# A change to a kernel

A Trainium2 kernel in raw Bass. Each change is traced through the code before it is run; then its result is given, and at the end why.

## The kernel

This version passes the check below. Parts that the changes do not touch are left out, as marked.

~~~python
from contextlib import ExitStack
import concourse.bass as bass
from concourse import mybir
P = 128
BANK = 512
F32 = mybir.dt.float32
I32 = mybir.dt.int32
U32 = mybir.dt.uint32
ALU = mybir.AluOpType
ACT = mybir.ActivationFunctionType
AX_X = mybir.AxisListType.X
WIN = 10
SPAN = 144
XWIN = 64
TPB = 16
BPS = 4
TPS = TPB * BPS
HT = 8
HPB = TPB // HT
HPS = TPS // HT
# ... lines 21 to 23 left out
TQ = TPB // 2
BPR = 2
QUADS = 4
QS = 32
CNT = 32
ONES = 32
SPLIT = 4
# ... lines 31 to 38 stand in the diff
PARTS = 2
LOW_BITS = 12
AR = 25
KB = 4
I16 = mybir.dt.int16
F32R = mybir.dt.float32r
def pe_tiles(rnd, k):
    first, some = sum(BY_PE[rnd][:k]), BY_PE[rnd][k]
    return [(first + j, sum(GT[:k + 1]) - some + j, HT * (k + 1) - some + j) for j in range(some)]
def gnn_program(nc, x, x_t, src_tiles, src_pe_rows, src_pe_cols, dst_rows, dst_tiles, ef_t, w1_diag, w2_io, w2_oi,
                ih_t, hh_t, gate_b, out):
    N, C = x.shape
    NSUP = dst_rows.shape[0]
# ... lines 52 to 56 left out
    CA = C + 1
    EDGE_TILES = 3125
    NBLK = NSUP * BPS
    NR = NBLK // BPR
    TPR = TPB * BPR
    NT = NSUP * TPS
    PAIRS = NSUP // 2
    PROWS = XWIN + HA
    GROUP = TQ * WIN
    Q = N // QUADS
    KP = N // (KB * AR)
    RP = 125
    RJ = Q // RP
    ROUNDS = 2
    JW = BANK // P
    STEPS = [(RP * j, RP * min(JW, RJ - j), j, min(JW, RJ - j)) for j in range(0, RJ, JW)]
# ... lines 73 to 81 left out
    def ring(rnd, i, par):
        whole = rnd * NSUP + par
        return whole % 2, i + (whole // 2 + 1)
# ... lines 85 to 88 left out
    def landed(rnd, i, par, b, half):
        buf, _ = ring(rnd, i, par)
# ... lines 91 to 93 left out
        first = pool_tiles(rnd, 0, b, half) - usual if par == 0 else 0
        last = pool_tiles(rnd, NSUP - 1, b, half) - usual if isinstance(i, int) and i == PAIRS else 0
        return i * (16 * usual) + 16 * (earlier + usual + first + last)
    def keys_use(rnd, i, par):
        buf, use = ring(rnd, i, par)
        return use - sum(ring(r, 0, 0)[0] == buf for r in range(rnd + 1))
# ... lines 100 to 102 left out
    def pe_total(rnd):
        return (NSUP - 1) * sum(sum(BY_PE[r]) for r in range(rnd))
    def pe_count(rnd, s, n):
        return pe_total(rnd) + (s - 1) * sum(BY_PE[rnd]) + n
    def pe_slot(rnd, par, n):
        return ((par + 1) * sum(BY_PE[rnd]) + n) % 2
# ... lines 109 to 111 left out
    low_d = nc.dram_tensor("low_d", [NR, BPR], F32, kind="Internal").ap()
# ... lines 113 to 115 left out
    shift_d = nc.dram_tensor("shift_d", [TQ, NR, 2 * BPR], F32, kind="Internal").ap()
    with ExitStack() as ctx:
        def sb(name, shape, dt=F32):
            return ctx.enter_context(nc.sbuf_tensor(name, shape, dt))
        def ps(name, shape):
            return ctx.enter_context(nc.psum_tensor(name, shape, F32))
        def sem(name):
            return ctx.enter_context(nc.semaphore(name))
# ... lines 124 to 128 left out
        bias = sb("bias", [P, 6])
        bias_rz = sb("bias_rz", [P, 2])
        spread_of = sb("spread_of", [P, QUADS])
        ident = sb("ident", [P, P])
        iota = sb("iota", [P, SPAN])
        lane = sb("lane", [GROUP, 1])
# ... lines 135 to 152 stand in the diff
        xg = sb("xg", [P, 2, TPS, CA])
        rel = sb("rel", [P, NT])
        fan = sb("fan", [P, 2, HT, CA, WIN])
        shared = sb("shared", [P, max(CA * BPS * TQ * WIN, 8 * GW + QUADS * RJ * C)])
        pev = shared[:, 0:CA * BPS * TQ * WIN].rearrange("p (i t n) -> p i t n", i=CA, n=WIN)
# ... lines 158 to 160 left out
        place = sb("place", [GROUP, 2 * BPS, SPAN])
        acc_all = sb("acc_all", [P, N + SPAN])
        acc = acc_all[0:CNT + C, :]
# ... lines 164 to 166 left out
        rel_x = sb("rel_x", [P, 1])
        h_xt = sb("h_xt", [HA, P])
        prod_x = sb("prod_x", [P, C, C])
        msg_x = sb("msg_x", [P, CNT + C])
        hot_x = sb("hot_x", [P, XWIN])
# ... lines 172 to 182 stand in the diff
        deg = counts[0:ONES + 1, 0:GW]
        share = counts[0:ONES + 1, GW:GW + NS * P].rearrange("k (c p) -> k c p", c=NS)
        spare = shared[:]
# ... lines 186 to 198 stand in the diff
                              for m in range(4))
        rows = spare[0:RP, 8 * GW:8 * GW + QUADS * RJ * C].rearrange(
            "p (q j c) -> p q j c", q=QUADS, j=RJ)
        cent = fan[:].rearrange("p k a b c -> p (k a b c)")[0:RP, 0:QUADS * RJ * C].rearrange(
            "p (q j c) -> p q j c", q=QUADS, j=RJ)
        ps_all = ps("ps_all", [P, 8 * BANK])
        ps_p = [ps_all[:, b * BANK:(b + 1) * BANK] for b in (0, 1)]
        ps_h = ps_all[:, 2 * BANK:3 * BANK]
        ps_g = [ps_all[:, b * BANK:b * BANK + AR * C] for b in (3, 6)]
        ps_agg = ps_all[:, 4 * BANK:5 * BANK]
        ps_x = ps_all[:, 4 * BANK:5 * BANK]
# ... lines 210 to 216 stand in the diff
        def ps_window(b, bank=5):
            return ps_all[:, bank * BANK + (b % 2) * SPAN:bank * BANK + (b % 2 + 1) * SPAN]
        s_net = sem("s_net")
        s_gru = sem("s_gru")
        s_dst = sem("s_dst")
# ... lines 222 to 230 left out
        s_iota = sem("s_iota")
        s_ident = sem("s_ident")
        s_tab = sem("s_tab")
# ... lines 234 to 239 left out
        s_xg = [[[sem(f"s_xg{k}_{b}_{f}") for f in range(HPB)] for b in range(BPS)] for k in range(2)]
        s_src = sem("s_src")
        s_key = sem("s_key")
        s_key_d = sem("s_key_d")
        s_keys = [sem(f"s_keys{k}") for k in range(2)]
# ... lines 245 to 250 stand in the diff
        s_xg_pe = sem("s_xg_pe")
        s_h = sem("s_h")
        s_relu = sem("s_relu")
        s_h_out = [sem(f"s_h_out{k}") for k in range(2)]
        s_h_in = [sem(f"s_h_in{k}") for k in range(2)]
# ... lines 256 to 301 left out
        def node_rows(table, c):
            off, w, _, jn = STEPS[c]
            return table.rearrange("(q n) c -> q n c", q=QUADS)[:, off:off + w, :].rearrange(
                "q (p j) c -> p q (j c)", j=jn)
        def step_rows(t, c):
            _, _, j, jn = STEPS[c]
# ... lines 308 to 314 left out
        def for_supers(eng, emit, many=1):
            first = 1 + (PAIRS - 1) % many
# ... lines 317 to 324 left out
        def is_first(i, par):
            return isinstance(i, int) and i == 0 and par == 0
        def is_last(i):
            return isinstance(i, int) and i == PAIRS
# ... lines 329 to 335 left out
        def wait_pos(eng, s, value):
            if not (isinstance(value, int) and value <= 0):
                eng.wait_ge(s, value)
        @block.sync
        def _(sp):
            for rnd in range(ROUNDS):
                def emit(i, par, rnd=rnd):
                    sup = 2 * i + par
                    done = rnd * NSUP + sup - 1
                    buf, _ = ring(rnd, i, par)
                    wait_pos(sp, s_super, done)
                    sp.dma_start(idx[:, buf, :], src_tiles[bass.ds(sup * P, P), :]).then_inc(s_idx[buf], 16)
                    if is_first(i, par) and rnd == 0:
                        sp.wait_ge(s_dst_nat, 16)
                    if rnd == 0:
                        wait_pos(sp, s_h, done * HPS)
                        sp.dma_start(ef[:, buf], ef_t[bass.ds(sup, 1)].rearrange("a r k e -> r (a k) e")).then_inc(
                            s_ef[buf], 16)
                    if is_first(i, par) and rnd == 0:
                        sp.dma_start(src_row.bitcast(I32), src_pe_rows).then_inc(s_src, 16)
                        sp.dma_start(src_col.bitcast(I32), src_pe_cols).then_inc(s_src, 16)
                        sp.dma_start(nodes_f[0],
                                     x.rearrange("(p n) c -> p (n c)", p=KP)).then_inc(s_node, 16)
                        sp.wait_ge(s_key, 1)
# ... lines 360 to 365 stand in the diff
                    if rnd == 0 and not is_first(i, par):
                        sp.wait_ge(s_relu, sup * HPS)
                        sp.dma_start(h_d[bass.ds(sup - 1, 1)].rearrange("a p w -> p (a w)"),
                                     h_sb[:, 1 - buf].rearrange("p t k -> p (t k)")).then_inc(s_h_out[1 - buf], 16)
                    if rnd > 0:
                        if is_first(i, par):
                            sp.wait_ge(s_h_out[0], 16 * (PAIRS + 1))
                            sp.wait_ge(s_h_out[1], 16 * PAIRS)
                        sp.wait_ge(s_p, done * QPS)
                        if isinstance(i, int) and i == 0 and par == 1:
                            sp.wait_ge(s_parts, rnd + 1)
                        sp.dma_start(h_sb[:, buf].rearrange("p t k -> p (t k)"),
                                     h_d[bass.ds(sup, 1)].rearrange("a p w -> p (a w)")).then_inc(s_h_in[buf], 16)
                    if is_first(i, par) and rnd > 0:
                        sp.wait_ge(s_g, pe_total(rnd))
                        sp.wait_ge(s_table, 16 * NS * rnd)
                        sp.dma_start(nodes_f[1],
                                     table2.rearrange("(p n) c -> p (n c)", p=KP)).then_inc(s_node, 16)
                for_supers(sp, emit)
                if rnd == 0:
                    for q in range(QUADS):
                        lo = QS * q + C
                        sp.dma_start(mh[lo:lo + C, 0:Q], x_t[:, q * Q:(q + 1) * Q]).then_inc(s_mh, 16)
                    sp.wait_ge(s_relu, NSUP * HPS)
                    last_buf, _ = ring(0, PAIRS, 0)
                    sp.dma_start(h_d[NSUP - 1], h_sb[:, last_buf].rearrange("p t k -> p (t k)")).then_inc(s_h_out[last_buf], 16)
                    sp.wait_ge(s_end, 1)
                    sp.dma_start(deg_d.unsqueeze(0), acc[CNT:CNT + 1, 0:N]).then_inc(s_deg_d, 16)
                    sp.wait_ge(s_deg_d, 16)
                    for q in range(QUADS):
                        whole = (NS - 1) * GW
                        sp.dma_start(deg[q * 8:q * 8 + NS - 1, :],
                                     deg_d[q * Q:q * Q + whole].rearrange("(c w) -> c w", w=GW)).then_inc(s_deg, 16)
                        sp.dma_start(deg[q * 8 + NS - 1:q * 8 + NS, 0:Q - whole],
                                     deg_d[q * Q + whole:(q + 1) * Q].unsqueeze(0)).then_inc(s_deg, 16)
            sp.wait_ge(s_super, ROUNDS * NSUP - 1)
            sp.wait_ge(s_p, (ROUNDS * NSUP - 1) * QPS)
            for c in range(NS):
                sp.dma_start(step_rows(xrows, c), node_rows(x, c)).then_inc(s_xrows, 16)
            sp.wait_ge(s_y, 1)
            for c in range(SPLIT):
                sp.dma_start(node_rows(out, c), step_rows(rows, c)).then_inc(s_out, 16)
            sp.wait_ge(s_out, 16 * NS)
            sp.wait_ge(s_table, 16 * NS * (ROUNDS - 1))
        @block.gpsimd
        def _(pool):
            pool.iota(lane[0:WIN, :], [[1, 1]], base=0, channel_multiplier=1,
# ... lines 413 to 419 stand in the diff
            pool.affine_select(out=ident[:], in_=ident[:], compare_op=ALU.not_equal, fill=1.0, base=0,
                               pattern=[[-1, P]], channel_multiplier=1).then_inc(s_ident, 1)
            for rnd in range(ROUNDS):
                rows_of = x if rnd == 0 else table2
                if rnd > 0:
                    pool.wait_ge(s_table, 16 * NS * rnd)
                def emit(i, par, rnd=rnd, rows_of=rows_of):
                    sup = 2 * i + par
                    buf, use = ring(rnd, i, par)
                    pool.wait_ge(s_idx[buf], 16 * use)
                    wait_pos(pool, s_super, rnd * NSUP + sup - 1)
                    for b in range(BPS):
                        for half in range(HPB):
                            behind = 2 * (b * HPB + half - LEAD + 1)
                            if not (rnd == 0 and isinstance(i, int) and i == 0):
                                wait_pos(pool, s_p, (rnd * NSUP + sup) * QPS + behind)
                                pool.nop(nofuse=True)
                            for at in pool_places(rnd, sup, b, half):
# ... lines 438 to 449 left out
                if rnd == ROUNDS - 1:
                    pool.wait_ge(s_rstd, 1)
                    pool.tensor_tensor(rows[:, :, SPLIT * JW:], cent[:, :, SPLIT * JW:],
                                       stat[:, 0, :, SPLIT * JW:].unsqueeze(3).to_broadcast(
                                           [RP, QUADS, RJ - SPLIT * JW, C]), ALU.mult).then_inc(s_y_pool, 1)
                if rnd < ROUNDS - 1:
# ... lines 456 to 459 left out
                    pool.memset(acc[:, N:N + SPAN], 0.0).then_inc(s_zero, 1)
        @block.scalar
        def _(act):
            act.wait_ge(s_idx[0], 16)
            act.dma_start(dst_nat[0:NR, :], dst_rows.rearrange("s (b e) -> (s b) e", e=TPR * P)).then_inc(s_dst_nat, 16)
            act.wait_ge(s_fill, FILLED_NET)
            act.dma_start(w1_sb[:], w1_diag).then_inc(s_net, 16)
            for j in range(2):
                act.dma_start(w2s[j * XWIN:j * XWIN + HA, :, j * C:(j + 1) * C], w2_io).then_inc(s_net, 16)
            act.dma_start(w2_sb[:], w2_oi).then_inc(s_net, 16)
            act.wait_ge(s_iota, 1)
            for t in range(1, TQ):
                act.dma_start(lane[t * WIN:(t + 1) * WIN, :], lane[0:WIN, :]).then_inc(s_lane, 16)
            act.wait_ge(s_dst_nat, 16)
            act.dma_start(dst_sb, dst_tiles).then_inc(s_dst, 16)
            act.wait_ge(s_base, 1)
            act.dma_start(base_d, base[:]).then_inc(s_base_d, 16)
            act.dma_start(low_d, low_less[:]).then_inc(s_base_d, 16)
# ... lines 478 to 484 stand in the diff
            act.dma_start(meta_d.rearrange("k (r b) -> r k b", b=BPR), meta_w[:]).then_inc(s_meta_w, 16)
            act.wait_ge(s_meta_w, 32)
            act.dma_start(meta[0:1, 0:2 * NBLK], meta_d.rearrange("k n -> (k n)").unsqueeze(0)).then_inc(s_meta, 16)
            for t in range(TQ):
                act.dma_start(slot_of[t * WIN:(t + 1) * WIN, :],
                              shift_d[t].rearrange("r g -> (r g)").unsqueeze(0)
                              .to_broadcast([WIN, NSUP * 2 * BPS])).then_inc(s_slot, 16)
            act.wait_ge(s_fill, FILLED_GRU)
            for q in range(QUADS):
# ... lines 494 to 497 left out
                act.dma_start(bias[h_of, :], gate_b).then_inc(s_gru, 16)
            def relu(sup, buf, k):
                act.wait_ge(s_h, sup * HPS + k + 1)
                act.activation(h_sb[:, buf, k * HT:(k + 1) * HT, :].rearrange("p t k -> p (t k)"),
                               ps_h[:, 0:HT * HA], ACT.Relu).then_inc(s_relu, 1)
            def keep_products(rnd, quad, b, k, times=1):
                ci = CA if rnd == 0 else C
                act.wait_ge(s_p, quad + 1)
                bank = ps_p[k % 2][0:PROWS, 0:2 * CA * WIN].rearrange(
                    "p (u i n) -> p u i n", u=2, i=CA)[:, :, 0:ci, :]
                at = b * TQ + 2 * k
                act.copy(pev[0:PROWS, 0:ci, at:at + 2, :].rearrange("p i u n -> p u i n"),
# ... lines 510 to 513 left out
                act.copy(agg_sb[:, 0:kinds, :].rearrange("p k g -> p (k g)"),
                         ps_agg[:, 0:kinds * GROUP]).then_inc(s_agg_sb, 1)
            def keep_turned(rnd, sup):
                kinds = 2 if rnd == 0 else 1
                act.wait_ge(s_turn, sup + 1)
# ... lines 519 to 524 stand in the diff
                    last = act.copy(mh[QS * q:QS * q + C, off:off + w],
                                    acc[0:C, q * Q + off:q * Q + off + w])
                last.then_inc(s_pack, 1)
            def to_rows(rnd, c):
                k = rnd * NS + c + 1
# ... lines 530 to 534 left out
                act.wait_ge(s_rows, rnd * NS + c + 1)
                act.activation(step_rows(rows, c), step_rows(cent, c), ACT.Square).then_inc(s_sq, 1)
            for k in range(HPS):
                relu(0, 0, k)
            act.wait_ge(s_iota, 2)
# ... lines 540 to 550 stand in the diff
                            if not is_empty(i, par, b * HPB + half):
                                after = halves_done(i, par, b * HPB + half) - 1
                                for k in range(half * QPB // HPB, (half + 1) * QPB // HPB):
                                    ends = (k + 1) % (QPB // HPB) == 0
                                    keep_products(rnd, sup * QPS + b * QPB + k, b, k,
                                                  times=1 + ends * after * (QPB // HPB))
                            if b == 1 and half == 1 and not is_first(i, par):
                                keep_turned(rnd, sup - 1)
                            if rnd == 0 and not is_last(i):
# ... lines 560 to 565 stand in the diff
                act.wait_ge(s_gru, 16 * GRU_LOADS)
                act.activation(warm[:], bias[:, 0:1], ACT.Sigmoid)
                act.wait_ge(s_end, rnd + 1)
                pack(rnd, 0)
                pack(rnd, 1)
                for c, (off, w, _, _) in enumerate(STEPS):
# ... lines 572 to 575 left out
                    act.activation(r_q[:, c % 2, 0:w], ps_all[:, R_BANK:R_BANK + w], ACT.Sigmoid,
                                   bias=bias_rz[:, 0:1])
                    act.activation(z_q[:, c % 2, 0:w], ps_all[:, Z_BANK:Z_BANK + w], ACT.Sigmoid,
                                   bias=bias_rz[:, 1:2]).then_inc(s_rz, 1)
# ... lines 580 to 582 left out
                    act.activation(n_q[:, c % 2, 0:w], t_q[:, c % 2, 0:w], ACT.Tanh,
                                   bias=bias[:, 2:3]).then_inc(s_n, 1)
# ... lines 585 to 590 left out
            act.activation(stat[:, 1], stat[:, 0], ACT.Sqrt, bias=eps[0:RP, :],
                           scale=1.0 / C).then_inc(s_sd, 1)
# ... lines 593 to 596 left out
        def _(pe):
            pe.wait_ge(s_net, 16 * NET_LOADS)
            def hidden(rnd, i, par, sup, k):
                buf, use = ring(rnd, i, par)
                if k == 0:
                    pe.wait_ge(s_ef[buf], 16 * use)
                wait_pos(pe, s_relu, sup * HPS + k)
                pe.matmul(ps_h[:, 0:HT * HA], ef[:, buf, k, :], w1_sb[:],
                          start=True, stop=True).then_inc(s_h, 1)
            def gather_rows(rnd, par, s, k):
                for j, (n, _, _) in enumerate(pe_tiles(rnd, k)):
                    count, slot = pe_count(rnd, s, n), pe_slot(rnd, par, n)
                    pe.wait_ge(s_src_hot, count + 1)
# ... lines 610 to 616 stand in the diff
                cols = (CA if rnd == 0 else C) * WIN
                pe.wait_ge(s_fan, sup * HPS + b * HPB + half + 1)
                for k in range(half * QPB // HPB, (half + 1) * QPB // HPB):
                    quad = sup * QPS + b * QPB + k
                    wait_pos(pe, s_pev, quad - 1)
                    for u in range(2):
                        for j in range(2):
                            t = 2 * j + u
                            last = pe.matmul(
                                ps_p[k % 2][j * XWIN:j * XWIN + HA, u * CA * WIN:u * CA * WIN + cols],
# ... lines 627 to 629 left out
                    ends = (k + 1) % (QPB // HPB) == 0
                    last.then_inc(s_p, 1 + ends * after * (QPB // HPB))
            def aggregate(rnd, sup):
                pe.wait_ge(s_pev, (sup + 1) * QPS)
                pe.wait_ge(s_super, sup + 1)
                for i in range(C):
                    for b in range(BPS):
                        last = pe.matmul(ps_agg[b * 2 * C:(b + 1) * 2 * C, 0:GROUP], w2s[0:PROWS, i, :],
                                         pev[0:PROWS, i, b * TQ:(b + 1) * TQ, :].rearrange("p t n -> p (t n)"),
                                         start=(i == 0), stop=(i == C - 1))
                if rnd == 0:
                    for b in range(BPS):
                        last = pe.matmul(ps_agg[b * 2 * C:(b + 1) * 2 * C, GROUP:2 * GROUP], pick[0:PROWS, :],
                                         pev[0:PROWS, C, b * TQ:(b + 1) * TQ, :].rearrange("p t n -> p (t n)"),
                                         start=True, stop=True)
                last.then_inc(s_agg, 1)
            def turn(rnd, sup):
                pe.wait_ge(s_agg_sb, sup + 1)
                for kind in range(2 if rnd == 0 else 1):
                    lo = 2 * GROUP + kind * P
                    last = pe.matmul(ps_agg[0:GROUP, lo:lo + P], agg_sb[:, kind, :], ident[:],
                                     start=True, stop=True)
                last.then_inc(s_turn, 1)
            def scatter(rnd, sup, pair, bank=5):
# ... lines 654 to 658 left out
                for b in (2 * pair, 2 * pair + 1):
                    for j in range(2):
                        last = pe.matmul(ps_window(b, bank)[0:rows_out, :], agg_t[:, 2 * b + j, 0:rows_out],
                                         place[:, 2 * b + j, :], start=(j == 0), stop=(j == 1))
                last.then_inc(s_sc, 1)
# ... lines 664 to 672 left out
            for rnd in range(ROUNDS):
                if rnd > 0:
                    pe.wait_ge(s_rows, NS * rnd)
                def emit(i, par, rnd=rnd):
                    s = 2 * i + par
                    sup = rnd * NSUP + s
                    buf, _ = ring(rnd, i, par)
                    if rnd == 0:
                        pe.wait_ge(s_relu, (sup + 1) * HPS)
# ... lines 682 to 725 left out
                pe.wait_ge(s_picked, pe_total(rnd + 1))
                scatter(rnd, rnd * NSUP + NSUP - 1, 1, bank=6)
                pe.wait_ge(s_gru, 16 * GRU_LOADS)
                pe.wait_ge(s_relu, NSUP * HPS)
                pe.wait_ge(s_agg_t, (rnd + 1) * NSUP)
                def transposes(c):
                    off, w, _, jn = STEPS[c]
# ... lines 733 to 735 left out
                    for j in range(jn):
                        col = TR_BANK0 + (c % 2) * BANK + j * P
                        nodes = mh[:, off:off + w].rearrange("c (p j) -> c j p", j=jn)[:, j, :]
                        last = pe.matmul(ps_all[0:RP, col:col + P], nodes,
                                         (ident if rnd < ROUNDS - 1 else center)[:], start=True, stop=True)
                    last.then_inc(s_tr, 1)
# ... lines 742 to 769 left out
        def _(dve):
            links = [0]
            def link(ins):
                links[0] += 1
                ins.then_inc(s_link, 1)
                dve.wait_ge(s_link, links[0])
# ... lines 776 to 783 left out
            for j in range(2):
                dve.memset(pick[j * XWIN + HID:j * XWIN + HA, j * C:(j + 1) * C], 1.0)
# ... lines 786 to 788 left out
            dve.memset(xg[:, :, :, C:CA], 1.0)
            dve.memset(agg_t[:], 0.0)
            dve.wait_ge(s_dst_nat, 16)
            by_tile = dst_nat[0:NR, :].rearrange("s (t e) -> s t e", t=TPR)
            dve.tensor_reduce(lo_hi[:, 0, :], by_tile, AX_X, ALU.min).then_inc(s_tab, 1)
            dve.tensor_reduce(lo_hi[:, 1, :], by_tile, AX_X, ALU.max).then_inc(s_tab, 1)
            dve.wait_ge(s_tab, 2)
            def by_block(t):
                return t.rearrange("s (b t) -> s b t", b=BPR)
            dve.tensor_reduce(low[:], by_block(lo_hi[:, 0, :]), AX_X, ALU.min).then_inc(s_tab, 1)
            dve.wait_ge(s_tab, 3)
# ... lines 800 to 808 stand in the diff
            link(dve.scalar_tensor_tensor(out=base[:], in0=shift[:], scalar=float(SPAN - WIN) + 0.5, in1=base[:],
                                          op0=ALU.is_ge, op1=ALU.mult))
            link(dve.tensor_tensor(base[:], lo_hi[:, 0, :], base[:], ALU.subtract))
            dve.drain().then_inc(s_base, 1)
            for j in range(2):
# ... lines 814 to 831 stand in the diff
            def key_of(key, src, whole):
                link(dve.tensor_scalar(whole.bitcast(I32), src.bitcast(I32), 0.5, 1.0 / AR, ALU.add, ALU.mult))
                link(dve.tensor_scalar(key, whole.bitcast(I32), float(AR), None, ALU.mult))
                link(dve.tensor_tensor(whole, src.bitcast(I32), key, ALU.subtract))
                link(dve.tensor_scalar(whole, whole, 0.0, float(AR), ALU.is_lt, ALU.mult))
                link(dve.tensor_tensor(key, key, whole, ALU.subtract))
            def split_nodes(rnd):
                dve.wait_ge(s_node, 16 * (rnd + 1))
                for lo in range(0, KB * AR * C, BANK):
                    w = min(BANK, KB * AR * C - lo)
                    whole, upper = nodes_f[rnd][:, lo:lo + w], upper_f[rnd][:, 0:w]
                    link(dve.tensor_scalar(upper.bitcast(U32), whole.bitcast(U32), LOW_BITS, LOW_BITS,
                                           ALU.logical_shift_right, ALU.logical_shift_left))
                    dve.tensor_copy(nodes_part[0][:, lo:lo + w], upper)
                    link(dve.tensor_tensor(nodes_part[1][:, lo:lo + w], whole, upper, ALU.subtract))
                dve.drain().then_inc(s_parts, 1)
            key_of(key_row, src_row, whole_row)
# ... lines 849 to 854 left out
            def relative(lo, hi):
# ... lines 856 to 859 left out
                at, more = cut(rel), prod_x[:].rearrange("p a b -> p (a b)")[:, 0:(hi - lo) * TPB]
                dve.tensor_tensor(at, cut(dst_sb), cut(base_b), ALU.subtract)
                link(dve.tensor_tensor(in_tiles(more), in_tiles(cut(base_b)),
                                       low_b[:, lo:hi].unsqueeze(2).to_broadcast([P, hi - lo, TPB]), ALU.subtract))
                link(dve.scalar_tensor_tensor(out=more, in0=at, scalar=float(WIN) - 0.5, in1=more,
                                              op0=ALU.is_ge, op1=ALU.mult))
                link(dve.tensor_tensor(at, at, more, ALU.add))
            relative(0, AHEAD)
            dve.wait_ge(s_meta, 16)
            dve.tensor_reduce(meta[0:1, 2 * NBLK:2 * NBLK + NSUP],
                              meta[0:1, NBLK:2 * NBLK].rearrange("a (s b) -> a s b", b=BPS), AX_X,
                              ALU.max).then_inc(s_more, 1)
            dve.wait_ge(s_more, 1)
            dve.wait_ge(s_slot, 16 * TQ)
# ... lines 874 to 881 stand in the diff
            sums_x = dve.alloc_register("sums_x")
            dve.reg_mov(sums_x, 0)
            start_x = dve.alloc_register("start_x")
            near = iota_ps[:, 0:WIN].unsqueeze(1).to_broadcast([P, HT, WIN])
            def one_hot(s, b, half, times=1):
                col = s * TPS + (b * TPB + half * HT)
                dve.tensor_tensor(hot[:, half], near,
                                  rel[:, bass.ds(col, HT)].unsqueeze(2).to_broadcast([P, HT, WIN]),
                                  ALU.is_equal).then_inc(s_hot, times)
            def spread(rnd, i, par, sup, b, half):
                buf, _ = ring(rnd, i, par)
                at = b * TPB + half * HT
                ci = CA if rnd == 0 else C
                dve.wait_ge(s_hot, sup * HPS + b * HPB + half + 1)
                wait_pos(dve, s_p, sup * QPS + (b * HPB + half - 1) * (QPB // HPB))
                dve.wait_ge(s_xg[buf][b][half], landed(rnd, i, par, b, half))
                if not is_first(i, par):
                    dve.wait_ge(s_xg_pe, pe_count(rnd, 2 * i + par, sum(BY_PE[rnd][:b * HPB + half + 1])))
                dve.tensor_tensor(fan[:, half, :, 0:ci, :],
                                  xg[:, buf, at:at + HT, 0:ci].unsqueeze(3).to_broadcast([P, HT, ci, WIN]),
                                  hot[:, half].unsqueeze(2).to_broadcast([P, HT, ci, WIN]),
                                  ALU.mult).then_inc(s_fan, halves_done(i, par, b * HPB + half))
            def rows_hot(rnd, s):
                wait_pos(dve, s_picked, pe_count(rnd, s, 0))
# ... lines 906 to 938 stand in the diff
                                  slot_of[:, bass.ds(s * 2 * BPS, 2 * BPS)].unsqueeze(2).to_broadcast(
                                      [GROUP, 2 * BPS, SPAN]),
                                  ALU.is_equal).then_inc(s_place, 1)
            def add_windows(rnd, s, sup, pair):
                rows_out = CNT + C if rnd == 0 else C
                for b in (2 * pair, 2 * pair + 1):
# ... lines 945 to 948 left out
                    window = acc[0:rows_out, bass.ds(start, SPAN)]
                    dve.tensor_tensor(window, window, ps_window(b)[0:rows_out, :], ALU.add).then_inc(s_add, 1)
            for rnd in range(ROUNDS):
# ... lines 952 to 954 left out
                def emit(i, par, rnd=rnd):
                    s = 2 * i + par
                    sup = rnd * NSUP + s
                    buf, _ = ring(rnd, i, par)
                    for b in range(BPS):
                        for half in range(HPB):
                            k = b * HPB + half
                            if not is_empty(i, par, k):
                                spread(rnd, i, par, sup, b, half)
                            if k + 1 < HPS:
                                if not is_empty(i, par, k + 1):
                                    one_hot(s, (k + 1) // HPB, (k + 1) % HPB, halves_done(i, par, k + 1))
                            elif not is_last(i):
# ... lines 968 to 989 stand in the diff
                                    relative(lo, min(NBLK, lo + CHUNK))
                            if not is_first(i, par):
                                if b == 1 and half == 0:
                                    places(s - 1, sup - 1)
# ... lines 994 to 1000 stand in the diff
                                          min_val=0, max_val=N // XWIN + 1)
                    with dve.If(more > 0):
                        if rnd == 0:
                            dve.wait_ge(s_relu, (sup + 1) * HPS)
# ... lines 1005 to 1008 left out
                        with dve.Fori(0, BPS) as b:
                            n_x = dve.value_load(meta[0:1, bass.ds(s * BPS + b + NBLK, 1)],
                                                 min_val=0, max_val=N // XWIN + 1)
                            with dve.If(n_x > 0):
                                start = dve.value_load(meta[0:1, bass.ds(s * BPS + b, 1)],
                                                       min_val=0, max_val=N)
                                with dve.Fori(0, TPB) as t:
# ... lines 1016 to 1018 left out
                                    dve.tensor_copy(x_x[:], xg[:, buf, bass.ds(b * TPB + t, 1), 0:C].rearrange(
# ... lines 1020 to 1049 left out
                if rnd == 0:
                    dve.wait_ge(s_h, NSUP * HPS)
# ... lines 1052 to 1058 left out
                last = rnd * NSUP + NSUP - 1
# ... lines 1060 to 1063 left out
                for b in range(BPS):
                    if b % 2 == 0:
                        dve.wait_ge(s_sc, 2 * last + b // 2 + 1)
                    wait_pos(dve, s_add, last * BPS + b)
                    window = acc[0:rows_out, bass.ds(starts[b], SPAN)]
                    dve.tensor_tensor(window, window, ps_window(b, 5 if b < 2 else 6)[0:rows_out, :],
                                      ALU.add).then_inc(s_add, 1)
                dve.drain().then_inc(s_end, 1)
                def mean(c):
                    off, w, _, _ = STEPS[c]
# ... lines 1074 to 1078 left out
                def before_n(c):
# ... lines 1080 to 1085 left out
                    dve.tensor_tensor(t, t, ps_all[:, IN_BANK:IN_BANK + w], ALU.add).then_inc(s_pre, 1)
                def new_h(c):
                    off, w, _, _ = STEPS[c]
# ... lines 1089 to 1092 left out
                    dve.tensor_tensor(h, n, t, ALU.add).then_inc(s_new, 1)
                def residual(c):
                    dve.wait_ge(s_tr, rnd * NS + c + 1)
                    dve.tensor_tensor(step_rows(cent, c), step_bank(c), step_rows(xrows, c), ALU.add).then_inc(s_rows, 1)
                def deviation(c):
                    _, _, j, jn = STEPS[c]
                    dve.wait_ge(s_sq, c + 1)
                    dve.tensor_reduce(stat[:, 0, :, j:j + jn], step_rows(rows, c), AX_X, ALU.add).then_inc(s_var, 1)
                if rnd == 0:
                    dve.wait_ge(s_gru, 16 * GRU_LOADS)
                    dve.wait_ge(s_mh, 16 * QUADS)
# ... lines 1104 to 1116 left out
                    dve.wait_ge(s_deg, 16 * 2 * QUADS)
# ... lines 1118 to 1137 left out
            dve.reciprocal(stat[:, 0], stat[:, 1]).then_inc(s_rstd, 1)
# ... lines 1139 to 1142 left out
def kernel(x, src, dst, edge_attr_13, L0_gnn_fnet_w1, L0_gnn_fnet_b1, L0_gnn_fnet_w2, L0_gnn_fnet_b2,
# ... lines 1144 to 1149 left out
    N, C = x.shape
# ... lines 1151 to 1154 left out
    NSUP = -(-E // SE)
# ... lines 1156 to 1193 left out
~~~

## The check

Each version is built for the chip and then run in the instruction-level simulator with its race detector on. The run must end, and the outputs must be finite and agree with the reference within bounds. A version can fail by a data race, a semaphore race, a deadlock, NaN or inf, wrong values, a read of memory that it has not written, or a refusal by the build. The simulator fills memory that was never written with NaN and refuses most reads of bytes that still belong to an earlier tile.

## Change 1, to the kernel above

~~~diff
--- before.py
+++ after.py
@@ -31,8 +31,9 @@
 AHEAD = 2 * BPS
 CHUNK = 12
 LN_EPS = 1e-5
-BY_PE = ((2, 3, 2, 2, 3, 2, 3, 2), (3, 3, 2, 2, 3, 2, 3, 2))
+BY_PE = ((3, 3, 2, 3, 3, 2, 3, 2), (3, 3, 3, 3, 3, 2, 3, 2))
 LEAD = 3
+LATE, EARLY = 0, 2
 PE_PAIRS = 7
 GT = [max(r[k] for r in BY_PE) for k in range(HPS)]
 TG = sum(GT)
@@ -135,18 +136,13 @@
         eps = sb("eps", [P, 1])
         center = sb("center", [P, P])
         warm = sb("warm", [P, 1])
-        lo_hi = sb("lo_hi", [NR, 2, TPR])
         low = sb("low", [NR, BPR])
         low_less = sb("low_less", [NR, BPR])
         base = sb("base", [NR, TPR])
         shift = sb("shift", [NR, TPR])
-        over = sb("over", [NR, TPR])
-        far = sb("far", [NR, TPR])
-        far_i = sb("far_i", [NR, TPR], I32)
         perm = sb("perm", [NR, TQ, 2 * BPR])
         meta_w = sb("meta_w", [NR, 2, BPR], I32)
         meta = sb("meta", [1, 2 * NBLK + NSUP], I32)
-        low_b = sb("low_b", [P, NBLK])
         idx = sb("idx", [P, 2, TPS], I32)
         ef = sb("ef", [EFR, 2, HPS, P])
         h_sb = sb("h_sb", [P, 2, TPS, HA])
@@ -172,11 +168,18 @@
         keys = sb("keys", [P, 2, TG * P], I16)
         at_pe = sb("at_pe", [P, NSUP * TG])
         parts = sb("parts", [P, PARTS, KB, AR * C], F32R)
-        src_hot = sb("src_hot", [P, 2, max(GT), KB, P], F32R)
+        src_hot = sb("src_hot", [P, 2, KB, max(GT) * P], F32R)
+        neg_key = sb("neg_key", [P, KB])
         at_hot = sb("at_hot", [P, TG, AR])
-        picked = sb("picked", [P, 2, C, AR])
-        stat = sb("stat", [RP, 2, QUADS, RJ])
+        picked = sb("picked", [P, 3, C, AR])
+        stat_all = sb("stat_all", [P, 2, QUADS, RJ])
         dst_nat = acc_all[:, 0:TPR * P].bitcast(I32)
+        rest = acc_all[0:NR, (2 * TPR + 32) * P:(2 * TPR + 32) * P + 5 * TPR]
+        lo_hi = rest[:, 0:2 * TPR].rearrange("s (k t) -> s k t", k=2)
+        over, far = (rest[:, m * TPR:(m + 1) * TPR] for m in (2, 3))
+        far_i = rest[:, 4 * TPR:5 * TPR].bitcast(I32)
+        stat = stat_all[0:RP]
+        low_b = stat_all[:].rearrange("p k q j -> p (k q j)")[:, 0:NBLK]
         base_b = mh[:]
         dst_sb = rel[:].bitcast(I32)
         counts = ef[:].rearrange("r a k e -> r (a k e)")
@@ -186,13 +189,13 @@
         h_flat = h_sb[:, 0].rearrange("p t k -> p (t k)")
         xrows = h_flat[0:RP, 0:QUADS * RJ * C].rearrange(
             "p (q j c) -> p q j c", q=QUADS, j=RJ)
-        src_row, whole_row = (spare[0:NSUP, m * TG * P:(m + 1) * TG * P] for m in range(2))
+        src_row, whole_row = spare[0:NSUP, 0:TG * P], acc_all[0:NSUP, 0:TG * P]
         stages = (acc_all[0:KP, TPR * P:], h_flat[0:KP, :])
         nodes_f = [t[:, 0:KB * AR * C] for t in stages]
         upper_f = [t[:, KB * AR * C:KB * AR * C + BANK] for t in stages]
         nodes_part = [parts[0:KP, m].rearrange("p k w -> p (k w)") for m in range(PARTS)]
         key_row, src_col, key_col = (acc_all[0:p, (TPR + m) * P:(TPR + m) * P + w] for p, m, w in
-                                     ((NSUP, 20, TG * P), (P, 42, NSUP * TG), (P, 52, NSUP * TG)))
+                                     ((NSUP, 20, TG * P), (P, 44, NSUP * TG), (P, 54, NSUP * TG)))
         whole_col = at_pe[:]
         key_out = src_row.bitcast(I16)[:, 0:TG * P]
         r_q, z_q, t_q, n_q = (spare[:, m * 2 * GW:(m + 1) * 2 * GW].rearrange("p (k w) -> p k w", k=2)
@@ -210,7 +213,6 @@
         iota_ps = ps_all[:, 7 * BANK:7 * BANK + SPAN]
         hot = ps_all[:, 7 * BANK + SPAN:7 * BANK + SPAN + 2 * HT * WIN].rearrange(
             "p (k t n) -> p k t n", k=2, n=WIN)
-        iota_key = ps_all[:, 7 * BANK + 480:7 * BANK + 480 + KB]
         R_BANK, Z_BANK, IN_BANK, HN_BANK, TR_BANK0 = (BANK * b for b in range(5))
         ps_inv = ps_all[:, 6 * BANK:7 * BANK]
         I_N, R, Z, H_N = range(4)
@@ -245,6 +247,7 @@
         s_node = sem("s_node")
         s_parts = sem("s_parts")
         s_at_hot = sem("s_at_hot")
+        s_src_far = sem("s_src_far")
         s_src_hot = sem("s_src_hot")
         s_g = sem("s_g")
         s_picked = sem("s_picked")
@@ -360,6 +363,7 @@
                         sp.dma_start(key_d, key_out).then_inc(s_key_d, 16)
                         sp.wait_ge(s_key_d, 16)
                     if not is_last(i):
+                        wait_pos(sp, s_src_hot, pe_total(rnd) if is_first(i, par) else pe_count(rnd, sup, 0))
                         sp.dma_start(keys[:, 1 - buf, :],
                                      key_d[bass.ds(sup + 1, 1), :].to_broadcast([P, TG * P])).then_inc(
                                          s_keys[1 - buf], 16)
@@ -413,7 +417,7 @@
                       allow_small_or_imprecise_dtypes=True).then_inc(s_iota, 1)
             pool.iota(iota[:], [[1, SPAN]], base=0, channel_multiplier=0,
                       allow_small_or_imprecise_dtypes=True).then_inc(s_iota, 1)
-            pool.iota(picked[:, 0, 0, 0:KB], [[AR, KB]], base=0, channel_multiplier=AR * KB,
+            pool.iota(neg_key[:], [[-AR, KB]], base=0, channel_multiplier=-AR * KB,
                       allow_small_or_imprecise_dtypes=True).then_inc(s_iota, 1)
             pool.memset(ident[:], 0.0)
             pool.drain()
@@ -478,7 +482,7 @@
             act.wait_ge(s_base_d, 32)
             act.dma_start(base_b, base_d.rearrange("r t -> (r t)").unsqueeze(0)
                           .to_broadcast([P, NT])).then_inc(s_base_b, 16)
-            act.dma_start(low_b[:], low_d.rearrange("r t -> (r t)").unsqueeze(0)
+            act.dma_start(low_b, low_d.rearrange("r t -> (r t)").unsqueeze(0)
                           .to_broadcast([P, NBLK])).then_inc(s_base_b, 16)
             act.wait_ge(s_tab, 11)
             act.dma_start(shift_d.rearrange("t r g -> r t g"), perm[:]).then_inc(s_meta_w, 16)
@@ -519,6 +523,21 @@
                 act.copy(agg_t[:].rearrange("p g (a k c) -> p g a k c", a=3, k=1)[:, :, 0:2 * kinds - 1:2, 0, :],
                          ps_agg[0:GROUP, 2 * GROUP:2 * GROUP + kinds * P].rearrange(
                              "p (k g c) -> p g k c", k=kinds, c=C)).then_inc(s_agg_t, 1)
+            def src_hots(rnd, i, par, s, k):
+                buf, use = ring(rnd, i, par)
+                first, some = sum(GT[:k + 1]) - BY_PE[rnd][k], BY_PE[rnd][k]
+                if k == 0:
+                    act.wait_ge(s_keys[buf], 16 * keys_use(rnd, i, par))
+                if k > 1:
+                    act.wait_ge(s_g, pe_count(rnd, s, sum(BY_PE[rnd][:k - 1])))
+                else:
+                    wait_pos(act, s_g, pe_count(rnd, s, 0) - (1 - k) * (0 if isinstance(s, int) and s == 1 else BY_PE[rnd][HPS - 1]))
+                for kb in range(KB):
+                    act.activation(src_hot[:, k % 2, kb, 0:some * P], keys[:, buf, first * P:(first + some) * P],
+                                   ACT.Abs, bias=neg_key[:, kb:kb + 1]).then_inc(s_src_far, 1)
+                act.wait_ge(s_src_far, KB * (HPS * (rnd * (NSUP - 1) + s - 1) + k + 1))
+                hot_of = src_hot[:, k % 2, :, 0:some * P]
+                act.activation(hot_of, hot_of.bitcast(F32), ACT.Relu, bias=1.0, scale=-1.0).then_inc(s_src_hot, some)
             def pack(rnd, c):
                 off, w, _, _ = STEPS[c]
                 for q in range(QUADS - 1):
@@ -540,11 +559,14 @@
             act.wait_ge(s_parts, 1)
             act.copy(acc_all[0:CNT + C, :], iota[0:CNT + C, 0:1].to_broadcast([CNT + C, N + SPAN])).then_inc(s_acc, 1)
             act.wait_ge(s_key_d, 16)
+            act.wait_ge(s_iota, 3)
             for rnd in range(ROUNDS):
                 def emit(i, par, rnd=rnd):
                     sup = rnd * NSUP + 2 * i + par
                     buf, _ = ring(rnd, i, par)
                     for b in range(BPS):
+                        if b == 0 and not is_last(i):
+                            src_hots(rnd, i + par, 1 - par, 2 * i + par + 1, 0)
                         if b == 0 and not is_first(i, par):
                             keep_agg(rnd, sup - 1)
                         for half in range(HPB):
@@ -560,6 +582,8 @@
                                 if b == 0 and half == 0:
                                     wait_pos(act, s_h_out[1 - buf], 16 * (i + par))
                                 relu(sup + 1, 1 - buf, b * HPB + half)
+                            if not is_last(i) and b * HPB + half + 1 < HPS:
+                                src_hots(rnd, i + par, 1 - par, 2 * i + par + 1, b * HPB + half + 1)
                 for_supers(act, emit)
                 keep_agg(rnd, rnd * NSUP + NSUP - 1)
                 keep_turned(rnd, rnd * NSUP + NSUP - 1)
@@ -610,7 +634,7 @@
                     wait_pos(pe, s_picked, count - 1)
                     for kb in range(KB):
                         for m in range(PARTS):
-                            last = pe.matmul(ps_g[slot], src_hot[0:KP, k % 2, j, kb, :], parts[0:KP, m, kb, :],
+                            last = pe.matmul(ps_g[slot], src_hot[0:KP, k % 2, kb, j * P:(j + 1) * P], parts[0:KP, m, kb, :],
                                              start=(kb == 0 and m == 0), stop=(kb == KB - 1 and m == PARTS - 1))
                     last.then_inc(s_g, 1)
             def products(rnd, sup, buf, b, half, after):
@@ -800,9 +824,9 @@
             low_t = low[:].unsqueeze(2).to_broadcast([NR, BPR, TPB])
             dve.tensor_tensor(by_block(shift[:]), by_block(lo_hi[:, 0, :]), low_t,
                               ALU.subtract).then_inc(s_tab, 1)
-            dve.tensor_tensor(by_block(far[:]), by_block(lo_hi[:, 1, :]), low_t,
+            dve.tensor_tensor(by_block(far), by_block(lo_hi[:, 1, :]), low_t,
                               ALU.subtract).then_inc(s_tab, 1)
-            dve.tensor_tensor(over[:], lo_hi[:, 1, :], lo_hi[:, 0, :], ALU.subtract).then_inc(s_tab, 1)
+            dve.tensor_tensor(over, lo_hi[:, 1, :], lo_hi[:, 0, :], ALU.subtract).then_inc(s_tab, 1)
             dve.wait_ge(s_tab, 6)
             dve.tensor_scalar(low_less[:], low[:], -float(XWIN), None, ALU.add)
             link(dve.tensor_scalar(base[:], shift[:], float(XWIN), None, ALU.add))
@@ -814,18 +838,18 @@
                 dve.tensor_copy(
                     perm[:].rearrange("s (k u) (b j) -> s b k u j", u=2, j=2)[:, :, :, :, j],
                     shift[:].rearrange("s (b k j u) -> s b k j u", b=BPR, j=2, u=2)[:, :, :, j, :])
-            link(dve.tensor_scalar(over[:], over[:], float(WIN) - 0.5, None, ALU.is_ge))
-            link(dve.scalar_tensor_tensor(out=over[:], in0=shift[:], scalar=float(SPAN - WIN) + 0.5, in1=over[:],
+            link(dve.tensor_scalar(over, over, float(WIN) - 0.5, None, ALU.is_ge))
+            link(dve.scalar_tensor_tensor(out=over, in0=shift[:], scalar=float(SPAN - WIN) + 0.5, in1=over,
                                           op0=ALU.is_ge, op1=ALU.max))
-            link(dve.scalar_tensor_tensor(out=far[:], in0=far[:], scalar=float(XWIN), in1=over[:],
+            link(dve.scalar_tensor_tensor(out=far, in0=far, scalar=float(XWIN), in1=over,
                                           op0=ALU.add, op1=ALU.mult))
-            dve.tensor_copy(far_i[:], far[:]).then_inc(s_tab, 1)
+            dve.tensor_copy(far_i, far).then_inc(s_tab, 1)
             dve.tensor_copy(meta_w[:, 0, :], low[:]).then_inc(s_tab, 1)
             dve.wait_ge(s_tab, 8)
-            dve.tensor_scalar(far_i[:], far_i[:], XWIN.bit_length() - 1, None,
+            dve.tensor_scalar(far_i, far_i, XWIN.bit_length() - 1, None,
                               ALU.logical_shift_right).then_inc(s_tab, 1)
             dve.wait_ge(s_tab, 9)
-            dve.tensor_reduce(meta_w[:, 1, :], by_block(far_i[:]), AX_X, ALU.max).then_inc(s_tab, 1)
+            dve.tensor_reduce(meta_w[:, 1, :], by_block(far_i), AX_X, ALU.max).then_inc(s_tab, 1)
             dve.wait_ge(s_tab, 10)
             dve.drain().then_inc(s_tab, 1)
             dve.wait_ge(s_src, 32)
@@ -874,8 +898,7 @@
             dve.wait_ge(s_lane, 16 * (TQ - 1))
             link(dve.tensor_scalar(slot_of[:], slot_of[:], lane[:, 0:1], None, ALU.add))
             dve.drain()
-            dve.wait_ge(s_iota, 3)
-            dve.tensor_copy(iota_key, picked[:, 0, 0, 0:KB])
+            dve.wait_ge(s_iota, 2)
             link(dve.tensor_copy(iota_ps, iota[:]))
             tiles_x = dve.alloc_register("tiles_x")
             dve.reg_mov(tiles_x, 0)
@@ -906,33 +929,25 @@
                 dve.tensor_tensor(at_hot[:], iota_ps[:, 0:AR].unsqueeze(1).to_broadcast([P, TG, AR]),
                                   at_pe[:, bass.ds(s * TG, TG)].unsqueeze(2).to_broadcast([P, TG, AR]),
                                   ALU.is_equal).then_inc(s_at_hot, 1)
-            def src_hots(rnd, i, par, s, k):
-                buf, use = ring(rnd, i, par)
-                if k == 0:
-                    dve.wait_ge(s_keys[buf], 16 * keys_use(rnd, i, par))
-                for j, (_, u, _) in enumerate(pe_tiles(rnd, k)):
-                    dve.tensor_tensor(src_hot[:, k % 2, j],
-                                      keys[:, buf, u * P:(u + 1) * P].unsqueeze(1).to_broadcast([P, KB, P]),
-                                      iota_key.unsqueeze(2).to_broadcast([P, KB, P]),
-                                      ALU.is_equal).then_inc(s_src_hot, 1)
             def early(rnd, k):
                 return pe_tiles(rnd, k)[:-2]
             def late(rnd, k):
                 return pe_tiles(rnd, k)[-2:]
-            def pick_rows(rnd, par, s, tiles):
-                for n, u, _ in tiles:
+            def pick_rows(rnd, par, s, tiles, place):
+                for j, (n, u, _) in enumerate(tiles):
                     if n == 0:
                         dve.wait_ge(s_at_hot, rnd * (NSUP - 1) + s)
-                    slot = pe_slot(rnd, par, n)
                     dve.wait_ge(s_g, pe_count(rnd, s, n) + 1)
-                    wait_pos(dve, s_xg_pe, pe_count(rnd, s, n) - 1)
-                    dve.tensor_tensor(picked[:, slot], ps_g[slot].rearrange("p (a c) -> p c a", a=AR),
+                    wait_pos(dve, s_xg_pe, pe_count(rnd, s, n - j))
+                    dve.tensor_tensor(picked[:, place + j], ps_g[pe_slot(rnd, par, n)].rearrange("p (a c) -> p c a", a=AR),
                                       at_hot[:, u].unsqueeze(1).to_broadcast([P, C, AR]),
                                       ALU.mult).then_inc(s_picked, 1)
-            def keep_rows(rnd, par, s, buf, tiles):
-                for n, _, at in tiles:
-                    dve.wait_ge(s_picked, pe_count(rnd, s, n) + 1)
-                    dve.tensor_reduce(xg[:, buf, at, 0:C], picked[:, pe_slot(rnd, par, n)], AX_X, ALU.add).then_inc(s_xg_pe, 1)
+            def keep_rows(rnd, par, s, buf, tiles, place):
+                if tiles:
+                    (n, _, at), many = tiles[0], len(tiles)
+                    dve.wait_ge(s_picked, pe_count(rnd, s, n) + many)
+                    dve.tensor_reduce(xg[:, buf, at:at + many, 0:C], picked[:, place:place + many], AX_X,
+                                      ALU.add).then_inc(s_xg_pe, many)
             def places(s, sup):
                 wait_pos(dve, s_sc, 2 * sup)
                 dve.tensor_tensor(place[:], iota_ps[0:GROUP].unsqueeze(1).to_broadcast([GROUP, 2 * BPS, SPAN]),
@@ -968,22 +983,21 @@
                                 one_hot(s + 1, 0, 0)
                             if k > 0:
                                 if not is_last(i):
-                                    keep_rows(rnd, 1 - par, s + 1, 1 - buf, early(rnd, k - 1))
-                                    pick_rows(rnd, 1 - par, s + 1, late(rnd, k - 1))
+                                    keep_rows(rnd, 1 - par, s + 1, 1 - buf, early(rnd, k - 1), EARLY)
+                                    pick_rows(rnd, 1 - par, s + 1, late(rnd, k - 1), LATE)
                             elif not is_first(i, par):
-                                keep_rows(rnd, par, s, buf, early(rnd, HPS - 1))
-                                pick_rows(rnd, par, s, late(rnd, HPS - 1))
+                                keep_rows(rnd, par, s, buf, early(rnd, HPS - 1), EARLY)
+                                pick_rows(rnd, par, s, late(rnd, HPS - 1), LATE)
                             if not is_last(i):
                                 if k == 0:
                                     rows_hot(rnd, s + 1)
                                 if is_first(i, par) and k == 0 and rnd > 0:
                                     split_nodes(rnd)
-                                src_hots(rnd, i + par, 1 - par, s + 1, k)
                             if k > 0:
                                 if not is_last(i):
-                                    keep_rows(rnd, 1 - par, s + 1, 1 - buf, late(rnd, k - 1))
+                                    keep_rows(rnd, 1 - par, s + 1, 1 - buf, late(rnd, k - 1), LATE)
                             elif not is_first(i, par):
-                                keep_rows(rnd, par, s, buf, late(rnd, HPS - 1))
+                                keep_rows(rnd, par, s, buf, late(rnd, HPS - 1), LATE)
                             if rnd == 0 and isinstance(i, int) and i == 0:
                                 lo = AHEAD + (par * HPS + k) * CHUNK
                                 if lo < NBLK:
@@ -994,7 +1008,7 @@
                                 if b == 3:
                                     add_windows(rnd, s - 1, sup - 1, half)
                             if not is_last(i):
-                                pick_rows(rnd, 1 - par, s + 1, early(rnd, k))
+                                pick_rows(rnd, 1 - par, s + 1, early(rnd, k), EARLY)
                     if is_first(i, par) and rnd == 0:
                         dve.wait_ge(s_acc, 1)
                     more = dve.value_load(meta[0:1, bass.ds(s + 2 * NBLK, 1)],
~~~

### Trace

1. Hunks, in order.
- `BY_PE` becomes (3,3,2,3,3,2,3,2) and (3,3,3,3,3,2,3,2). `LATE, EARLY = 0, 2` are new.
- `lo_hi`, `over`, `far`, `far_i` move into `rest` in `acc_all`. `low_b` moves into `stat_all`, which now has P partitions.
- `src_hot` is relaid as [P, 2, KB, max(GT)*P]. `neg_key` is new. `picked` has 3 places.
- `whole_row` moves to `acc_all[0:NSUP, 0:TG*P]`. `src_col`/`key_col` move to 44 and 54. `iota_key` goes.
- `s_src_far` is new, and SP waits on `s_src_hot` before loading `keys`.
- The Pool iota writes `neg_key`.
- `src_hots` moves from the Vector engine to ACT, as Abs then Relu.
- PE indexes the new layout. `pick_rows`/`keep_rows` take a place, and one reduce handles up to two tiles.

2. Tile counts. GT = (3,3,3,3,3,2,3,2), so TG = 22. The old GT was (3,3,2,2,3,2,3,2), TG 20. The round sums are 21 and 22. `early` is `[:-2]`, at most one tile at place 2. `late` is two tiles at places 0 and 1. `picked` has 3 places, so these fit. `key_row` at column (TPR+20)*P has width 22*128, so it ends at (TPR+42)*P. With TPR = 32 that is column 74*128 = 9472. `src_col` at TPR+44 is column 9728 and `key_col` at TPR+54 is column 11008. Each has width NSUP*22.

3. NSUP: 3125 edge tiles over TPS = 64 give 49 super-blocks (PAIRS 24, odd count as `is_last` needs). NSUP*TG = 1078 columns, under the 1280 between 44 and 54. `src_col` ends at 10806, `key_col` at 12086. The `rest` region starts at (2*32+32)*128 = 12288 and is 160 columns wide. No overlap with 12086. `stages[0]` is columns from 4096, `nodes_f` of width KB*AR*C = 100C. C is not printed: PROWS = XWIN+HA and `QS*q + C` with QS 32 bound C at 32, so `nodes_f` is at most 3200 wide, to 7296, hence below `key_row`, which starts at column 6656 = (32+20)*128. Question: does this clash?

4. `nodes_f[0]` with C = 16 is 1600 wide plus 512 of `upper_f`, ending at 6208, below 6656. `2 * C * BPS` output partitions in `ps_agg[b*2*C:...]` must be at most 128, so C ≤ 16. Those two starts are not changed by the diff, and only `key_row` grows at its far end. `rest` ends at 12448, and acc_all is N+SPAN wide. N is divisible by QUADS*RP = 500 and by KB*AR = 100, with KP = N/100 ≤ 128. For 3125 edge tiles `key_col` formerly reached (32+52)*128 + 980 = 11732, so N is at least about 11600. The exact N is not printed. KP ≤ 128 and N a multiple of 500 allow 12000 or 12500. At 12000, N+SPAN = 12144 and `rest` would overrun; at 12500 it is 12644. Keys: 125 KP with RP = 125 suggests 12500, but the line is out of print.

5. `whole_row` at `acc_all[0:49, 0:2816]` lies over `dst_nat` = columns 0..4095, all partitions. `dst_nat` is read by the two `tensor_reduce` on the Vector engine, followed by `dve.wait_ge(s_tab, 2)`. `key_of(key_row, src_row, whole_row)` writes after `s_tab` reached 10 and a drain, so the reads are complete. Another visible writer is ACT's load, waited through `s_dst_nat`.

6. `src_row` at `spare[0:49, 0:2816]`: `counts` is `ef`, of size 2*HPS*P = 2*8*128 = 2048 for `ef[:]`. `spare` is `shared[:]`, of width max(CA*BPS*TQ*WIN, 8*GW + QUADS*RJ*C). With CA 17 the first is 17*4*8*10 = 5440. The former two of 2560 filled 5120; two of 2816 would be 5632 and no longer fit, which explains the move. `src_row` alone fits.

7. `lo_hi` in acc_all: the last reads are before `dve.drain().then_inc(s_base, 1)` for `base`, and `far_i` is read by the reduce into `meta_w` before `wait_ge(s_tab, 10)`. ACT overwrites acc with `act.copy(acc_all[0:CNT+C, ...])` after `s_parts` reaches 1, from a Vector drain later in the same stream. NR = 98 rows. Rows beyond CNT+C are not rewritten, but `acc` names only those. Closed by `act.wait_ge(s_parts, 1)`.

8. `low_b` in `stat_all`: 196 columns needed, NBLK = 49*4. stat_all has 2*QUADS*RJ; with N = 12500, Q = 3125, RJ = 25: 2*4*25 = 200. It fits. At N = 12000, Q/125 = 24 gives 192, under 196, so 12500 agrees with the author's layout. `low_b` is read in `relative`, only in the first pairs of round 0 (`isinstance(i, int) and i == 0`). `stat` is written by `deviation`, in the last round, by the same Vector engine; ACT writes `stat[:,1]` later. No overlap in time.

9. SBUF growth: `src_hot` is 2*4*384*4 = 12288 bytes, as before (max GT 3). `keys` grows 2*2*128*2 = 1024 bytes, `at_pe` 49*2*4 = 392, `at_hot` 200, `picked` 16*25*4 = 1600. Removed: `lo_hi` 256, three of 128, `low_b` 784. Net near +1.8 KiB, minus nothing else. The total cannot be formed from the print; the author's reuse of scratch points to tightness.

10. ACT operand legality. `keys` is I16 in, `src_hot` F32R out, with a [P,1] fp32 bias `neg_key[:, kb:kb+1]`. -AR*kb - 100p + key: key is a multiple of 25, integers exact in fp32. Abs gives 0 or at least 25; Relu(1 - d) gives 1 or 0. Equals the old `is_equal`. Round to F32R of 0..12500 with 1-pass precision: any rounding leaves values ≥25 large and 0 exact. The second activation reads `hot_of.bitcast(F32)` of the same bytes and writes in place. `bias=1.0` as immediate: the Trainium skill states scale and bias may be immediates. Whether the builder requires a registered constant for 1.0 is not shown; `eps[0:RP, :]` used as a bias in the Sqrt suggests care on this, but Copy and scale forms print immediates. By the Trainium skill, Abs and Relu appear as filler functions in every table set, so no wrong table.

11. Partition extent: `neg_key` is filled by Pool on all P; ACT waits `s_iota, 3` before the loop. The Vector engine now waits 2 for `iota`; the three Pool iotas each add 1 in turn on a strict FIFO, and `lane` is the first. ACT's own earlier waits 1 and 2 stand.

12. ACT waits for `s_src_far`. Per k, KB = 4 increments, total 4*(8*(rnd*48 + s-1)+k+1). First trip rnd 0, s 1, k 0: 4. Last of round 0, s = 48, k = 7: 4*(8*47+8) = 1536; round 1, s = 1, k 0: 4*(8*48+1) = 1540. Consistent.

13. WAR on `src_hot` slot k%2: for k > 1 the wait is `s_g ≥ pe_count(rnd, s, sum(BY_PE[:k-1]))`, all of tiles through k-2, correct. For k = 1, the previous user is step 7 of s-1, `pe_count(rnd, s, 0)`: correct. For k = 0, the previous is k = 6 of s-1: pe_count(s,0) - BY_PE[7] = -2. For s = 1 the subtrahend is 0, so it waits for all of the former round. `isinstance(s, int) and s == 1` holds for i = 0, par 0 peeled, where 2*i+par+1 = 1.

14. `keys` WAR: SP waits `s_src_hot ≥ pe_count(rnd, sup, 0)` before loading sup+1 into 1-buf. That buffer held sup-1's keys; count for s ≤ sup-1 complete is pe_count(rnd, sup, 0) = pe_total + (sup-1)*21. Right. At first, `pe_total(rnd)` covers the former round. `s_src_hot` rises by `some` on the second activation, after the Abs reads completed through the `s_src_far` wait.

15. Deadlock check. PE gathers for s+1,k need `s_src_hot`; ACT issues k+1 after its half-k work `keep_products(k)` and `relu`. `src_hots(k=0)` stands first in the block, before `keep_agg(sup-1)`, and waits for `s_g` of step 6 of s, issued by PE in the preceding block. PE's step 7 gathers need `s_picked ≥ count-1` from the Vector engine; `pick_rows(late(7))` happens at k = 0 of the next block. ACT's k = 1 wait therefore asks for all of step 7's gathers. The last gather needs `s_picked` up to count-1, so the one before must be picked, by the Vector engine at k = 0 after `spread(0)`. `spread(0)` needs `s_hot`, `s_xg`, `s_p` and `s_xg_pe ≥ pe_count(rnd, s, BY_PE[0])`, all earlier work.

16. ACT's k = 1 call follows `keep_products` of half 0, waiting `s_p` of quads 0..1 from PE, fed by `s_fan` from `spread(0)`. PE's order of gathers against products lies in unprinted lines 682 to 725, unchanged by the diff; step 7 gathers were already picked in the next block. For BY_PE two tiles in k = 7, `early` is empty, so both are picked at k = 0 as late: PE's second gather needs no pick of the first only within two banks `ps_g`. The slot parity `((par+1)*sum + n) % 2` is counted: round 1 sum 22 is even, round 0 sum 21, alternate parity by par, with pe_count running (s-1)*21, consistent. Across rounds: round 0 ends at 48*21 = 1008.

17. `pick_rows` waits for `s_xg_pe ≥ pe_count(n - j)`. For late with n the second-last and j 0: all earlier tiles reduced, including early. For early at place 2 with n the first of k+1: all of k kept, which includes late(k), kept just before. For late, `keep_rows(early)` precedes it in program order. So no wait on a later instruction. For k with two tiles early is empty, `keep_rows` skips. `s_xg_pe` gets `many` = 2 from one reduce; totals match.

18. The reduce writes `xg[:, buf, at:at+many, 0:C]` from `picked[:, place:place+many]`, [P,2,C,25] over X to [P,2,C]. Are the two `at` consecutive? `HT*(k+1) - some + j`: yes. At many = 1 output [P,1,C] matches. xg in these tiles against Pool's gathers: `pool_places` takes the remainder from BY_PE, unprinted, and `pool_tiles` follows the same constants.

19. `pe_tiles` u = sum(GT[:k+1]) - some + j; `first` in ACT is the same. In round 0 with k = 2, some = 2, GT 3: u = 7,8; fine. The host `kernel()` for `src_pe_rows` is unprinted but depends on TG. `src_hots` WAR against the RAW on PE: PE waits `s_src_hot ≥ count+1`; all `some` arrive together. Good.

20. `split_nodes` on the Vector engine in round 1 writes `parts` and stages in `h_flat`; the removed Vector wait on `s_keys` there carried no other ordering. `parts` in round 1 is overwritten after `s_node`, whose DMA waits `s_g ≥ pe_total`. PE's wait on `s_parts` is in left-out lines, unchanged. Formerly `src_hots` followed `split_nodes` on the Vector engine, so `s_src_hot` implied `parts` of round 1 were written. Is PE now unguarded? The printed `gather_rows` head waits `s_src_hot`; lines 682 to 725 are unseen. `s_parts` is incremented by `dve.drain()` and SP waits `rnd + 1` on it, so in the old code a PE wait on `s_parts` may or may not have existed.

21. Following step 20: if PE lacked the wait, round 0 would be covered for ACT, which waits `s_parts, 1` before its loop and so before `s_src_hot`. Round 1 is not covered by ACT: `src_hots` there waits only `s_keys`, `s_g` and its own `s_src_far`. So round 1's first gather depends on an unprinted PE wait. PE at round start prints only `pe.wait_ge(s_rows, NS * rnd)`; the diff adds nothing there. The hunk at 610 shows `wait_pos(pe, s_picked, count - 1)` directly above `for kb`, after `pe.wait_ge(s_src_hot, count + 1)` at about line 609. Nothing is hidden in between, since the hunk's first line is 610. Only the emit lines could hold an `s_parts` wait.

22. Forecast: the layouts, counts and slot hazards close. The riskiest access is PE's read of `parts` in round 1, which formerly rode on `s_src_hot` from the Vector engine. The deciding lines 682 to 725 are out of print. A race there is the leading way to fail, with the `rest` bound behind it, but no printed line establishes the absence of the PE wait. In round 1 the order was implied by the moved producer, and the only printed `s_parts` waits are ACT's for 1 and SP's. The printed evidence leans to a race between `split_nodes` and the first gather of round 1.

Verdict before the run: it fails with a data race (chance of passing: 46 in 100).

### Result

The version passed the check. It also gave the right result on a Trainium2 chip.

## Why change 1 passed

A near version failed with a data race:

~~~text
RaceCondition: Single-core race (core 0)
WRITE(keys) without proper synchronization with prior op READ(keys) which is Activation instruction #109, but this WRITE is only synchronized with Activation instructions through #102. The current op is SDMA packets on HWDGE queue of SP (qSPDynamicHW) engines 0,1,2,3,4,5,6,7,8,9,10,11,12,13,14,15 (#13 on engine 0).
Prior Instruction I-2094 : ACT Activation out=[dt.float32r@src_hot_set+2688:[[3072, 128], [1, 256]]] in=[dt.int16@keys_set+5376:[[5632, 128], [1, 256]], dt.float32@neg_key_set+3:[[4, 128], [1, 1]], 1, 0] func=ActivationFunctionType.Abs  update:S[s_src_far]++1
[cut]
~~~

From that version to this one:

~~~diff
--- before.py
+++ after.py
@@ -364,4 +364,5 @@
                         sp.wait_ge(s_key_d, 16)
                     if not is_last(i):
+                        wait_pos(sp, s_src_hot, pe_total(rnd) if is_first(i, par) else pe_count(rnd, sup, 0))
                         sp.dma_start(keys[:, 1 - buf, :],
                                      key_d[bass.ds(sup + 1, 1), :].to_broadcast([P, TG * P])).then_inc(
~~~

The change moves the reads of `keys` from the Vector engine to ACT. SP refills `keys[:, 1 - buf, :]` by DMA, and the earlier wait `wait_pos(sp, s_super, done)` evidently does not cover ACT's reads.

The added line is `wait_pos(sp, s_src_hot, pe_total(rnd) if is_first(i, par) else pe_count(rnd, sup, 0))`. In round 0 with `sup` = 2 it asks for 21, which is every tile of s = 1, the last user of that buffer. At the start of round 1 `pe_total` gives 48*21 = 1008, where `pe_count(1, 0, 0)` would give only 986. The count covers reads because the `Relu` that raises it follows `act.wait_ge(s_src_far, ...)`, so the `Abs` reads are complete.

The near version lacks only this line. Its message names READ(keys) by Activation #109 against an SP DMA write synchronized only through #102. The offset 5376 is 2816 + 20*128 (buffer 1, k = 7), and `neg_key_set+3` is kb = 3: the last `Abs` of a super-block, likely s = 1.

The deciding rule comes from the message: a DMA write must be ordered after an earlier engine read. The Trainium skill's page on architecture agrees that engines run in parallel and synchronize only through semaphores. The chip run gave the right result.

The trace in hindsight. Step 22 went wrong. Step 20 rightly noticed that `s_src_hot` no longer follows `split_nodes`. But step 22 says the evidence "leans to a race" while admitting that "no printed line establishes the absence of the PE wait". It assumed that the old order rested on the moved producer alone. The print shows a completion signal counted per round, `dve.drain().then_inc(s_parts, 1)`, and SP waiting on `rnd + 1`. That made a PE wait plausible but did not prove one. What orders PE's round 1 read of `parts` is not printed, and the passing run reported no race there.

Step 14 had closed the real risk, with the right counts for round 0 (in round 1 each super-block adds 22, not its 21), but step 22 did not rank it as the riskiest place. Step 6 used only the first term of `shared`'s width. The second, `8 * GW + QUADS * RJ * C`, is likely 5600 (GW likely 500). Two rows of 2816 need 5632, so its conclusion stands. The `rest` bound of step 4 did not fail either. Step 3 says "hence below `key_row`" although 7296 is above 6656; only the bound C ≤ 16 of step 4 separates the two. Step 8 overlooks that `relative(0, AHEAD)` also reads `low_b` before the loop, which does no harm. Step 15 says that the gather before the last must be picked first, but `wait_pos(pe, s_picked, count - 1)` leaves the immediately preceding gather unpicked, so step 7's two gathers need only the picks through step 6.

To carry over. When reads of a DMA-refilled buffer move to another engine, check that the refill waits on a count raised after that engine's last read, including at the change of round.
